# A change to a kernel

A Trainium2 kernel in Tile for eight cores. Each change is traced through the code before it is run; then its result is given, and at the end why.

## The inputs

The reference program's inputs, by name, type and shape, before any split over the cores:

~~~text
x: bfloat16 [64, 256, 256]
adj: bfloat16 [64, 256, 256]
L0_gnn_W_ioux: bfloat16 [512, 256]
L0_gnn_b_ioux: bfloat16 [512]
L0_gnn_W_iouh: bfloat16 [512, 256]
L0_gnn_b_iouh: bfloat16 [512]
L0_gnn_W_coux: bfloat16 [256, 256]
L0_gnn_b_coux: bfloat16 [256]
L0_gnn_W_couh: bfloat16 [256, 256]
L0_gnn_b_couh: bfloat16 [256]
L1_gnn_W: bfloat16 [256, 256]
L1_gnn_b: bfloat16 [256]
L2_gnn_Wv: bfloat16 [256, 256]
L2_gnn_bv: bfloat16 [256]
L2_gnn_Wk: bfloat16 [256, 256]
L2_gnn_bk: bfloat16 [256]
L2_gnn_Wq: bfloat16 [256, 256]
L2_gnn_bq: bfloat16 [256]
L2_gnn_Wo: bfloat16 [256, 256]
L2_gnn_bo: bfloat16 [256]
L3_gnn_Wq: bfloat16 [256, 256]
L3_gnn_bq: bfloat16 [256]
L3_gnn_Wk: bfloat16 [256, 256]
L3_gnn_bk: bfloat16 [256]
L3_gnn_Wv: bfloat16 [256, 256]
L3_gnn_bv: bfloat16 [256]
L3_gnn_Wo: bfloat16 [256, 256]
L3_gnn_bo: bfloat16 [256]
~~~

## The kernel

This version passes the check below. Lines that stand in the diff are not repeated here, as marked.

~~~python
# ... lines 1 to 4 stand in the diff
BF = mybir.dt.bfloat16
ALU = mybir.AluOpType
ACT = mybir.ActivationFunctionType
# ... lines 8 to 53 stand in the diff
                        pattern=[[-1, 128]], channel_multiplier=1)
        ones = cp.tile([128, 128], BF, name="ones")
        V.memset(ones[:], 1.0)
        warm = cp.tile([128, 1], BF, name="warm")
        S.activation(warm[:], ones[:, 0:1], ACT.Tanh)
        mhalf = cp.tile([128, 2], F32, name="mhalf")
        V.memset(mhalf[:], -0.5)
        e0 = cp.tile([128, 128], BF, name="e0")
# ... lines 62 to 74 stand in the diff
        for nm, ko in (("L0_gnn_W_coux", 2), ("L0_gnn_W_ioux", 4), ("L0_gnn_W_iouh", 4), ("L0_gnn_W_couh", 2),
                       ("L1_gnn_W", 2)):
            wnat[nm] = cp.tile([128, ko, 256], BF, name="n_" + nm)
        bt = cp.tile([128, 12], BF, name="bt")
        def ldb(b, ea, ex):
            ld(ea, ADJ[b][:], ins["adj"][b].rearrange("(c p) f -> p c f", p=128))
            ld(ex, X[b][:], ins["x"][b].rearrange("(c p) f -> p c f", p=128))
        ldb(0, nc.sync, nc.scalar)
        ldb(1, nc.sync, nc.scalar)
        ldw(nc.scalar, wnat["L0_gnn_W_coux"][:], "L0_gnn_W_coux")
        ldb(2, nc.sync, nc.sync)
        ldw(nc.scalar, wnat["L0_gnn_W_ioux"][:], "L0_gnn_W_ioux")
        ldb(3, nc.sync, nc.sync)
        for nm in ("L0_gnn_W_iouh", "L0_gnn_W_couh"):
            ldw(nc.scalar, wnat[nm][:], nm)
        for k, (nm, n) in enumerate((("L0_gnn_b_ioux", 4), ("L0_gnn_b_iouh", 4), ("L0_gnn_b_coux", 2),
                                     ("L0_gnn_b_couh", 2))):
            off = (0, 4, 8, 10)[k]
            ld(nc.scalar, bt[:, off:off + n], ins[nm].rearrange("(c p) -> p c", p=128))
        for b in range(4, 8):
            ldb(b, nc.sync, nc.sync)
        ldw(nc.sync, wnat["L1_gnn_W"][:], "L1_gnn_W")
        W = {}
        for nm in ("L2_gnn_Wv", "L2_gnn_Wk", "L2_gnn_Wq", "L2_gnn_Wo", "L3_gnn_Wv", "L3_gnn_Wk", "L3_gnn_Wq",
                   "L3_gnn_Wo"):
            W[nm] = cp.tile([128, 2, 256], BF, name="w_" + nm)
            ldw(nc.sync, W[nm][:], nm)
        b2 = cp.tile([128, 10], BF, name="b2")
        for k, nm in enumerate(("L2_gnn_bq", "L2_gnn_bk", "L3_gnn_bq", "L3_gnn_bk", "L3_gnn_bv")):
            ld(nc.sync, b2[:, 2 * k:2 * k + 2], ins[nm].rearrange("(c p) -> p c", p=128))
        for k, nm in enumerate(("L1_gnn_b", "L2_gnn_bv", "L2_gnn_bo", "L3_gnn_bo")):
            ld(nc.sync, brow[0:1, k, :], ins[nm].rearrange("(o f) -> o f", o=1))
        bg = cp.tile([128, 4], F32, name="bg")
        bc = cp.tile([128, 2], F32, name="bc")
        b2f = cp.tile([128, 10], F32, name="b2f")
        WT = {}
        for nm, src in wnat.items():
            WT[nm] = cp.tile([128, 2, src.shape[1] * 128], BF, name="t_" + nm)
        wgx, wgh = WT["L0_gnn_W_ioux"], WT["L0_gnn_W_iouh"]
        wcx, wch = WT["L0_gnn_W_coux"], WT["L0_gnn_W_couh"]
        w1 = WT["L1_gnn_W"]
        def wtrans(nm):
            src = wnat[nm]
            ko = src.shape[1]
            for k in range(2):
                p = ps([128, ko * 128], BF)
# ... lines 121 to 132 stand in the diff
        HT = [pp.tile([128, 2, 4, 128], BF, name=f"ht{g}") for g in range(2)]
        A0, LD, ADJTS, M01, RS, DIS, DCOL = [], [], [], [], [], [], []
        for b in range(8):
            A0.append(pp.tile([128, 2, 256], BF, name=f"a0{b}"))
            LD.append(pp.tile([128, 2, 128], BF, name=f"ld{b}"))
            ADJTS.append(pp.tile([128, 2, 256], BF, name=f"adjts{b}"))
            M01.append(pp.tile([128, 2, 256], BF, name=f"m01{b}"))
            RS.append(pp.tile([128, 256], BF, name=f"rs{b}"))
            DIS.append(pp.tile([128, 2], F32, name=f"dis{b}"))
        for k in range(2):
            DCOL.append(pp.tile([128, 2, 128], BF, name=f"dcol{k}"))
# ... lines 144 to 149 stand in the diff
            p = ps([128, 2, 256], BF)
            for j in range(2):
                for i in range(2):
# ... lines 153 to 159 stand in the diff
                    T.matmul(pd[:, i:i + 1], adjt[:, j, i * 128:(i + 1) * 128], ones[:, 0:1], start=(j == 0),
                             stop=(j == 1))
            dg = wp.tile([128, 2], F32, name="dg", bufs=4)
            V.tensor_scalar(dg[:], pd[:], 1e-30, None, ALU.max)
            nz = wp.tile([128, 2], F32, name="nz", bufs=4)
            V.tensor_scalar(nz[:], pd[:], 0.0, None, ALU.not_equal)
# ... lines 166 to 175 stand in the diff
                    T.transpose(p[:, d, c * 128:(c + 1) * 128], X[b][:, c, d * 128:(d + 1) * 128], ident[:])
            V.tensor_copy(XT[g][:, :, bi, :], p[:])
            pa = ps([128, 2, 256])
            for j in range(2):
                for i in range(2):
# ... lines 181 to 188 stand in the diff
                                pattern=[[-1, 128]], channel_multiplier=1)
            for c in range(2):
                blk = a0[:, c, c * 128:(c + 1) * 128]
                G.affine_select(out=ldt[:, c, :], in_=blk, compare_op=ALU.is_gt, fill=0.0, base=0,
                                pattern=[[1, 128]], channel_multiplier=-1)
            pu = ps([128, 2, 256])
            for c in range(2):
                for k in range(2):
                    T.matmul(pu[:, c, :], XT[g][:, k, bi, c * 128:(c + 1) * 128], wcx[:, k, :], start=(k == 0),
# ... lines 198 to 204 stand in the diff
                T.matmul(px[:, d, 0:128], X[b][:, 0, dd], udt[:, 0, :], start=True, stop=False)
                T.matmul(px[:, d, 0:128], X[b][:, 1, dd], a0[:, 1, 0:128], start=False, stop=True)
                T.matmul(px[:, d, 128:256], X[b][:, 1, dd], udt[:, 1, :], start=True, stop=True)
            S.copy(XP0[g][:, :, bi, :], px[:])
            pn = ps([128, 2, 256])
            T.matmul(pn[:, 0, :], udt[:, 0, :], X[b][:, 0, :], start=True, stop=False)
# ... lines 211 to 230 stand in the diff
                c, hf = divmod(t, 2)
                o64 = 64 * hf
                blk = slice(64 * t, 64 * t + 64)
                def gate_x(p, o0, wx):
                    for o in range(2):
                        oo = slice((o0 + o) * 128, (o0 + o + 1) * 128)
                        for k in range(2):
                            T.matmul(p[:, o, :], wx[:, k, oo], XT[g][:, k, :, blk], start=(o == 0 and k == 0),
                                     stop=False, skip_group_check=True)
                def gate_h(p, o0, wh, rhs, bias, scale):
                    s = lt((128, 2, 4, 64))
                    for o in range(2):
                        oo = slice((o0 + o) * 128, (o0 + o + 1) * 128)
                        for k in range(2):
                            T.matmul(p[:, o, :], wh[:, k, oo], rhs[:, k, :, :], start=False, stop=(k == 1),
                                     skip_group_check=True)
                        S.activation(s[:, o].rearrange("p b n -> p (b n)"), p[:, o, :], ACT.Tanh,
# ... lines 248 to 253 stand in the diff
                        b = 4 * g + bi
                        if c == 1:
                            T.matmul(xp[:, d, bi, :], H[g][:, bi, 0, dd], A0[b][:, 0, 128 + o64:128 + o64 + 64],
# ... lines 257 to 292 stand in the diff
        NVA = 4
        VA = [pp.tile([128, 2, 8, 33], BF, name=f"va{k}") for k in range(NVA)]
        for k in range(NVA):
            G.memset(VA[k][:], 1.0)
        def tail_consts():
            V.tensor_copy(b2f[:], b2[:])
            V.tensor_copy(b2v[:, :, 0:1], b2[:, 8:10].unsqueeze(2))
            pb = ps([128, 256])
            for k in range(2):
# ... lines 302 to 308 stand in the diff
            for c in range(2):
                V.bn_stats(st[:, c, :], y[:, c, :])
            for c in range(2):
                V.bn_aggr(mv[:, c, :], st[:, c, :])
# ... lines 313 to 319 stand in the diff
            return o
        def transpose_x(x):
            p = ps([128, 2, 256], BF)
            for d in range(2):
                for c in range(2):
                    T.transpose(p[:, d, c * 128:(c + 1) * 128], x[:, c, d * 128:(d + 1) * 128], ident[:])
            o = tt()
            V.tensor_copy(o[:], p[:])
            return o
        def tail(b):
# ... lines 330 to 338 stand in the diff
                    T.matmul(p[:, d, :], x1[:, j, d * 128:(d + 1) * 128], ADJTS[b][:, j, :], start=(j == 0),
# ... lines 340 to 364 stand in the diff
                for o in range(2):
                    for k in range(2):
                        T.matmul(p[:, o, :], W[w][:, k, o * 128:(o + 1) * 128], xt[:, k, :], start=(k == 0),
                                 stop=(k == 1))
                    S.activation(s[:, o, :], p[:, o, :], func, bias=b2f[:, bias + o:bias + o + 1])
# ... lines 370 to 395 stand in the diff
                S.activation(pr[:, i, :], sc[:, i, :], ACT.Exp, bias=nm_[:, i:i + 1], scale=-1.0,
                             accum_out=den[:, i:i + 1])
# ... lines 398 to 434 stand in the diff
                    T.matmul(p[:, c, :], xt[:, k, c * 128:(c + 1) * 128], W["L3_gnn_Wv"][:, k, :], start=(k == 0),
                             stop=(k == 1))
            va = VA[b % NVA]
# ... lines 438 to 444 stand in the diff
                        T.matmul(sps[h][:, j, :], k_[32 * h:32 * h + 32, hh, j * 128:(j + 1) * 128],
                                 q[32 * h:32 * h + 32, hh, :], start=True, stop=True)
                for h in range(4):
                    S.activation(pt[:, h], sps[h][:], ACT.Exp, scale=float(32 ** -0.5))
                for eng, h0, h1 in ((G, 0, 1 + hh), (V, 1 + hh, 4)):
# ... lines 450 to 458 stand in the diff
                    for j in range(2):
                        T.matmul(p[:, h, :], PR[h // 4][:, h % 4, j, i * 128:(i + 1) * 128], va[:, j, h, :],
                                 start=(j == 0), stop=(j == 1))
                rd = wp.tile([128, 8, 1], F32, name="rd", bufs=4)
# ... lines 463 to 500 stand in the diff
~~~

## The check

Each version is built for the chip and then run in the instruction-level simulator with its race detector on. The run must end, and the outputs must be finite and agree with the reference within bounds. A version can fail by a data race, a semaphore race, a deadlock, NaN or inf, wrong values, a read of memory that it has not written, or a refusal by the build. The simulator fills memory that was never written with NaN and refuses most reads of bytes that still belong to an earlier tile. Tile gives a tile its slot at its first write; tiles of one tag take their slots in the order in which the code first writes them, while other ready work may be reordered; a deadlock over slots is found when the kernel is built.

## Change 1, to the kernel above

~~~diff
--- before.py
+++ after.py
@@ -1,4 +1,3 @@
-import heapq
 import concourse.tile as tile
 from concourse import mybir
 F32 = mybir.dt.float32
@@ -8,46 +7,242 @@
 AX = mybir.AxisListType
 NEG = 9000000000000000.0
 GRP = [list(range(8))]
+class Buf:
+    def __init__(self, kind, shape, dtype, real=None, avail=0.0):
+        self.kind, self.shape, self.dtype, self.real, self.avail = kind, list(shape), dtype, real, avail
+        self.acc, self.left, self.slot = [], 0, None
+    def __getitem__(self, idx):
+        idx = idx if isinstance(idx, tuple) else (idx,)
+        box = []
+        for k, n in enumerate(self.shape):
+            s = idx[k] if k < len(idx) else slice(None)
+            box.append((s, s + 1) if isinstance(s, int) else s.indices(n)[:2])
+        return View(self, [("get", idx)], box)
+    def base(self):
+        if self.real is not None:
+            return self.real
+        ap = self.slot[:]
+        if self.kind == "ps" and self.dtype == BF:
+            ap = ap.bitcast(BF)
+        n = 1
+        for s in self.shape[1:]:
+            n *= s
+        ap = ap[:, 0:n]
+        if len(self.shape) > 2:
+            names = "abcd"[:len(self.shape) - 1]
+            ap = ap.rearrange("p (%s) -> p %s" % (" ".join(names), " ".join(names)),
+                              **dict(zip(names, self.shape[1:])))
+        return ap
+class View:
+    def __init__(self, buf, ops, box):
+        self.buf, self.ops, self.box = buf, ops, box
+    def _add(self, *op):
+        return View(self.buf, self.ops + [op], self.box)
+    def __getitem__(self, idx):
+        return self._add("get", idx)
+    def rearrange(self, *a, **k):
+        return self._add("call", "rearrange", a, k)
+    def unsqueeze(self, *a):
+        return self._add("call", "unsqueeze", a, {})
+    def broadcast_to(self, *a):
+        return self._add("call", "broadcast_to", a, {})
+    def ap(self):
+        x = self.buf.base()
+        for o in self.ops:
+            x = x[o[1]] if o[0] == "get" else getattr(x, o[1])(*o[2], **o[3])
+        return x
+    def free(self):
+        n = 1
+        for a, z in self.box[1:]:
+            n *= z - a
+        return n
+def overlap(x, y):
+    return all(a < d and c < b for (a, b), (c, d) in zip(x, y))
+class Op:
+    __slots__ = ("eng", "fn", "cost", "preds", "succs", "bufs", "prio", "npred", "ready", "end", "start", "views")
+class Plan:
+    def __init__(self, engines, slots):
+        self.eng, self.slots, self.ops, self.prio, self.gates = engines, slots, [], 0, []
+    def handle(self, e):
+        plan = self
+        class H:
+            def __getattr__(self, name):
+                return lambda *a, **k: plan.rec(e, name, a, k)
+        return H()
+    def rec(self, e, name, a, k):
+        out = k.get("out", a[0] if a else None)
+        writes = [out] + ([k["accum_out"]] if k.get("accum_out") is not None else [])
+        ins_ = [v for v in list(a) + list(k.values()) if isinstance(v, View) and all(v is not w for w in writes)]
+        if name == "tensor_tensor_reduce":
+            writes.append(a[-1])
+            ins_ = [v for v in ins_ if v is not a[-1]]
+        h = getattr(self.eng[e], name)
+        def fn():
+            h(*[x.ap() if isinstance(x, View) else x for x in a],
+              **{q: (x.ap() if isinstance(x, View) else x) for q, x in k.items()})
+        return self.add(e, fn, self.cost(e, name, a, k, out, ins_), ins_, writes)
+    def cost(self, e, name, a, k, out, ins_):
+        n = out.free()
+        if e == "T":
+            if name == "matmul":
+                kk = a[1].box[0]
+                return max(n * 0.507e-3, 0.033) / (4 if kk[1] - kk[0] == 32 else 1)
+            return 0.066
+        src = ins_[0].buf if ins_ else out.buf
+        psum = any(v.buf.kind == "ps" for v in ins_[:1]) or out.buf.kind == "ps"
+        ptr = sum(1 for v in ins_ if v.free() <= 2 and v is not ins_[0])
+        if e == "S":
+            return ((61 if psum else 112) + n) / 1200.0 + 0.093 * ptr
+        if e == "V":
+            allbf = all(v.buf.dtype == BF for v in ins_ if v.free() > 2) and out.buf.dtype == BF
+            if name in ("tensor_tensor", "tensor_add", "tensor_sub", "tensor_mul"):
+                acc = 2 if allbf and not any(v.buf.kind == "ps" for v in ins_) else 1
+            elif name == "tensor_scalar":
+                acc = 4 if allbf and not psum else 1
+            elif name == "tensor_copy":
+                acc = 2 if allbf else 1
+            else:
+                acc = 1
+            if name in ("bn_stats", "tensor_tensor_reduce", "tensor_reduce", "bn_aggr"):
+                n = ins_[0].free()
+            return (66 + n / acc) / 960.0 + 0.06 * ptr
+        if name == "tensor_tensor":
+            return 0.664 if n <= 2 else 0.089 + 2.26 * n / 1200.0 * (1.2 if out.buf.dtype != BF else 1)
+        return 0.09 + n / 1200.0
+    def add(self, e, fn, cost, reads, writes, extra=()):
+        o = Op()
+        o.eng, o.fn, o.cost, o.prio, o.views = e, fn, cost, (self.prio, len(self.ops)), None
+        preds = {}
+        i = len(self.ops)
+        def dep(j, lat):
+            if preds.get(j, -1) < lat:
+                preds[j] = lat
+        for v in reads:
+            for box, j, w in v.buf.acc:
+                if w and overlap(box, v.box):
+                    dep(j, 0.13 if self.ops[j].eng == e else 0.19)
+        for v in writes:
+            for box, j, w in v.buf.acc:
+                if overlap(box, v.box):
+                    dep(j, 0.0 if self.ops[j].eng == e else 0.12)
+        for v in reads:
+            v.buf.acc.append((v.box, i, False))
+        for v in writes:
+            v.buf.acc.append((v.box, i, True))
+        for j in self.gates + list(extra):
+            dep(j, 0.0)
+        o.bufs = []
+        o.ready = 0.0
+        for v in list(reads) + list(writes):
+            if v.buf not in o.bufs:
+                o.bufs.append(v.buf)
+                v.buf.left += 1
+            o.ready = max(o.ready, v.buf.avail)
+        o.preds, o.succs, o.npred, o.start, o.end = preds, [], len(preds), None, None
+        for j, lat in preds.items():
+            self.ops[j].succs.append((i, lat))
+        self.ops.append(o)
+        return i
+    def schedule(self):
+        ops, free_at = self.ops, {e: 0.0 for e in ("T", "S", "V", "G", "Q")}
+        slots = {k: [(0.0, n, s) for n, s in enumerate(v)] for k, v in self.slots.items()}
+        avail = {e: [] for e in free_at}
+        for i, o in enumerate(ops):
+            if o.npred == 0:
+                avail[o.eng].append(i)
+        order, left = [], len(ops)
+        while left:
+            best = None
+            for e, lst in avail.items():
+                cand = []
+                for i in lst:
+                    o = ops[i]
+                    t, need = max(o.ready, free_at[e]), {}
+                    for b in o.bufs:
+                        if b.real is None and b.slot is None:
+                            need[b.kind] = need.get(b.kind, 0) + 1
+                    ok = True
+                    for kind, n in need.items():
+                        fs = sorted(s[0] for s in slots[kind])
+                        if len(fs) < n:
+                            ok = False
+                            break
+                        t = max(t, fs[n - 1])
+                    if ok:
+                        cand.append((t, o.prio, i))
+                if cand:
+                    t0 = min(c[0] for c in cand)
+                    c = min((c for c in cand if c[0] <= t0 + 1e-9), key=lambda c: c[1])
+                    if best is None or (c[0], c[1]) < (best[0], best[1]):
+                        best = c
+            if best is None:
+                raise ValueError("no slot left: %d operations not placed %s %s" % (
+                    left, {k: len(v) for k, v in slots.items()},
+                    [(e, ops[i].prio, [b.kind for b in ops[i].bufs if b.real is None and b.slot is None])
+                     for e, lst in avail.items() for i in lst][:40]) + str({(id(b) % 9999, b.left, tuple(b.shape)): [
+                         (j, o.eng) for j, o in enumerate(ops) if b in o.bufs and o.start is None]
+                         for o in ops for b in o.bufs if b.kind == "ps" and b.slot is not None and b.left}))
+            t, _, i = best
+            o = ops[i]
+            for b in o.bufs:
+                if b.real is None and b.slot is None:
+                    fs = slots[b.kind]
+                    ok = [s for s in fs if s[0] <= t + 1e-9]
+                    s = min(ok)
+                    fs.remove(s)
+                    b.slot, b.sid = s[2], s[1]
+            o.start, o.end = t, t + o.cost
+            free_at[o.eng] = o.end
+            avail[o.eng].remove(i)
+            for j, lat in o.succs:
+                q = ops[j]
+                q.ready = max(q.ready, o.end + lat)
+                q.npred -= 1
+                if q.npred == 0:
+                    avail[q.eng].append(j)
+            for b in o.bufs:
+                b.left -= 1
+                b.last = max(getattr(b, "last", 0.0), o.end)
+                if b.left == 0 and b.real is None:
+                    slots[b.kind].append((b.last + 0.1, b.sid, b.slot))
+            order.append(i)
+            left -= 1
+        self.order = sorted(order, key=lambda i: (ops[i].start, order.index(i)) if False else ops[i].start)
+        return max(o.end for o in ops)
+    def emit(self):
+        for i in self.order:
+            self.ops[i].fn()
 def input_shard_spec():
     s = (("core_a", "core_b", "hbm"), None, None)
     return {"x": s, "adj": s}
 def kernel(tc, ins, outs):
     nc = tc.nc
     out = outs[0]
-    V, S, T, G = nc.vector, nc.scalar, nc.tensor, nc.gpsimd
     every = [nc.dram_tensor(f"every{b}", [8, 128, 512], BF) for b in range(8)]
     with (
-        tc.sbuf_pool(name="const", bufs=1) as cp,
-        tc.sbuf_pool(name="pers", bufs=1) as pp,
-        tc.sbuf_pool(name="work", bufs=2) as wp,
-        tc.sbuf_pool(name="tiles", bufs=30) as tp,
-        tc.sbuf_pool(name="ltiles", bufs=16) as lp,
-        tc.sbuf_pool(name="ftiles", bufs=6) as fp,
-        tc.sbuf_pool(name="ptiles", bufs=5) as ptp,
-        tc.psum_pool(name="ps", bufs=8) as psp,
+        tc.sbuf_pool(name="const", bufs=1) as cpool,
+        tc.psum_pool(name="ps", bufs=1) as pspool,
     ):
+        slots = {}
+        for kind, n, width, dt in (("t", 29, 512, BF), ("l", 14, 512, BF), ("f", 6, 512, F32), ("pt", 5, 2048, BF),
+                                   ("h", 6, 256, BF)):
+            slots[kind] = [cpool.tile([128, width], dt, name=f"slot_{kind}{k}") for k in range(n)]
+        slots["ps"] = [pspool.tile([128, 512], F32, name=f"bank{k}") for k in range(8)]
+        plan = Plan({"V": nc.vector, "S": nc.scalar, "T": nc.tensor, "G": nc.gpsimd}, slots)
+        V, S, T, G = (plan.handle(e) for e in "VSTG")
+        seq = [0]
+        class cp:
+            @staticmethod
+            def tile(shape, dt, name, bufs=0):
+                seq[0] += 1
+                return Buf("real", shape, dt, real=cpool.tile(list(shape), dt, name=f"{name}_{seq[0]}"))
+        pp = wp = cp
         def ps(shape, dt=F32):
-            return psp.tile(shape, dt, name="ps", tag="ps")
+            return Buf("ps", shape, dt)
         def tt(shape=(128, 2, 256)):
-            return tp.tile(list(shape), BF, name="t", tag="t")
+            return Buf("t", shape, BF)
         def lt(shape=(128, 2, 256)):
-            return lp.tile(list(shape), BF, name="l", tag="l")
-        def run(items):
-            heap, n = [], 0
-            for st, gen, fol in items:
-                heapq.heappush(heap, (st, n, gen, fol))
-                n += 1
-            while heap:
-                t, _, gen, fol = heapq.heappop(heap)
-                try:
-                    dt = next(gen)
-                except StopIteration:
-                    for d, g_, f_ in fol:
-                        heapq.heappush(heap, (t + d, n, g_, f_))
-                        n += 1
-                    continue
-                heapq.heappush(heap, (t + dt, n, gen, fol))
-                n += 1
+            return Buf("l", shape, BF)
         ident = cp.tile([128, 128], BF, name="ident")
         G.memset(ident[:], 1.0)
         G.affine_select(out=ident[:], in_=ident[:], compare_op=ALU.is_equal, fill=0.0, base=0,
@@ -62,13 +257,16 @@
         V.memset(e0[:], 0.0)
         V.memset(e0[0:1, :], 1.0)
         brow = cp.tile([128, 4, 256], BF, name="brow")
-        G.memset(brow[:], 0.0)
+        nc.gpsimd.memset(brow.real[:], 0.0)
         X, ADJ = [], []
         for b in range(8):
             X.append(pp.tile([128, 2, 256], BF, name=f"x{b}"))
             ADJ.append(pp.tile([128, 2, 256], BF, name=f"adj{b}"))
+        arrive = [2.0]
         def ld(eng, dst, src):
-            eng.dma_start(out=dst, in_=src)
+            eng.dma_start(out=dst.ap(), in_=src)
+            arrive[0] += 0.42 if dst.free() >= 256 else 0.15
+            dst.buf.avail = arrive[0]
         def ldw(eng, dst, nm):
             ld(eng, dst, ins[nm].rearrange("(c p) f -> p c f", p=128))
         wnat = {}
@@ -121,12 +319,10 @@
                 for o in range(ko):
                     T.transpose(p[:, o * 128:(o + 1) * 128], src[:, o, k * 128:(k + 1) * 128], ident[:])
                 V.tensor_copy(WT[nm][:, k, :], p[:])
-                yield 0.5
         def gate_bias():
             V.tensor_add(bg[:], bt[:, 0:4], bt[:, 4:8])
             V.tensor_scalar(bg[:], bg[:], 0.5, None, ALU.mult)
             V.tensor_add(bc[:], bt[:, 8:10], bt[:, 10:12])
-            yield 1
         XT = [pp.tile([128, 2, 4, 256], BF, name=f"xt{g}") for g in range(2)]
         XP0 = [pp.tile([128, 2, 4, 256], BF, name=f"xp0{g}") for g in range(2)]
         H = [pp.tile([128, 4, 2, 256], BF, name=f"h{g}") for g in range(2)]
@@ -144,6 +340,7 @@
         for g in range(2):
             G.memset(HT[g][:], 0.0)
             G.memset(DCOL[g][:], 0.0)
+        hready = []
         def prep(b):
             g, bi = divmod(b, 4)
             a0, ldt, adjts, m01, rs, dis = A0[b], LD[b], ADJTS[b], M01[b], RS[b], DIS[b]
@@ -153,7 +350,6 @@
                     T.transpose(p[:, j, i * 128:(i + 1) * 128], ADJ[b][:, i, j * 128:(j + 1) * 128], ident[:])
             adjt = lt()
             S.copy(adjt[:], p[:])
-            yield 1.5
             pd = ps([128, 2])
             for i in range(2):
                 for j in range(2):
@@ -166,10 +362,9 @@
             dinv = wp.tile([128, 2], F32, name="dinv", bufs=4)
             V.reciprocal(dinv[:], dg[:])
             V.tensor_mul(dinv[:], dinv[:], nz[:])
-            diag = wp.tile([128, 2, 128], BF, name="diag", bufs=3)
+            diag = Buf("h", [128, 2, 128], BF)
             for i in range(2):
                 V.tensor_scalar(diag[:, i, :], ident[:], dinv[:, i:i + 1], None, ALU.mult)
-            yield 1.5
             p = ps([128, 2, 256], BF)
             for d in range(2):
                 for c in range(2):
@@ -181,8 +376,7 @@
                     T.matmul(pa[:, j, i * 128:(i + 1) * 128], adjt[:, i, j * 128:(j + 1) * 128], diag[:, i, :],
                              start=True, stop=True)
             S.copy(a0[:], pa[:])
-            yield 1.5
-            udt = wp.tile([128, 2, 128], BF, name="ud", bufs=4)
+            udt = Buf("h", [128, 2, 128], BF)
             for c in range(2):
                 blk = a0[:, c, c * 128:(c + 1) * 128]
                 G.affine_select(out=udt[:, c, :], in_=blk, compare_op=ALU.is_ge, fill=0.0, base=0,
@@ -198,7 +392,6 @@
                              stop=(k == 1))
             th = lt()
             S.activation(th[:], pu[:], ACT.Tanh, scale=0.5)
-            yield 1.5
             px = ps([128, 2, 256])
             for d in range(2):
                 dd = slice(d * 128, (d + 1) * 128)
@@ -211,20 +404,18 @@
             T.matmul(pn[:, 0, :], a0[:, 1, 0:128], X[b][:, 1, :], start=False, stop=True)
             T.matmul(pn[:, 1, :], udt[:, 1, :], X[b][:, 1, :], start=True, stop=True)
             V.scalar_tensor_tensor(H[g][:, bi, :, :], pn[:], 0.5, th[:], ALU.mult, ALU.add)
-            yield 6
+            hready.append(len(plan.ops) - 1)
             G.tensor_tensor(dis[:], dg[:], mhalf[:], ALU.pow)
             G.tensor_tensor(dis[:], dis[:], nz[:], ALU.mult)
             V.tensor_scalar(m01[:], adjt[:], 0.0, None, ALU.is_gt)
             for j in range(2):
                 V.tensor_scalar(adjts[:, j, :], adjt[:, j, :], dis[:, j:j + 1], None, ALU.mult)
-            yield 2
             dcol = DCOL[b % 2]
             V.tensor_copy(dcol[:, :, 0:1], dis[:].unsqueeze(2))
             pr = ps([128, 256])
             for j in range(2):
                 T.matmul(pr[:], dcol[:, j, :], adjt[:, j, :], start=(j == 0), stop=(j == 1))
             S.copy(rs[:], pr[:])
-            yield 1
         def l0(g):
             for ph in range(8):
                 t = ph // 2
@@ -248,6 +439,8 @@
                                      bias=bias[:, o0 + o:o0 + o + 1], scale=scale)
                     return s
                 xp = ps([128, 2, 4, 64])
+                first = len(plan.ops)
+                plan.gates = hready[4 * g:4 * g + 4] if ph == 0 else [cfirst]
                 for d in range(2):
                     dd = slice(d * 128, (d + 1) * 128)
                     for bi in range(4):
@@ -257,36 +450,42 @@
                                      start=True, stop=False)
                         T.matmul(xp[:, d, bi, :], H[g][:, bi, c, dd], LD[b][:, c, o64:o64 + 64], start=(c == 0),
                                  stop=True)
+                plan.gates = []
                 xps = lt((128, 2, 4, 64))
                 V.tensor_add(xps[:], xp[:], XP0[g][:, :, :, blk])
                 pr_ = ps([128, 2, 256])
+                plan.gates = [first] + ([trfirst] if ph else [])
+                first = len(plan.ops)
                 gate_x(pr_, 0, wgx)
-                yield 1.9
+                plan.gates = []
                 r = gate_h(pr_, 0, wgh, xps, bg, 0.5)
                 V.tensor_scalar(r[:], r[:], 0.5, 0.5, ALU.mult, ALU.add)
                 q = lt((128, 2, 4, 64))
                 V.tensor_mul(q[:], r[:], xps[:])
-                yield 1.6
                 pz = ps([128, 2, 256])
+                plan.gates = [first]
+                first = len(plan.ops)
                 gate_x(pz, 2, wgx)
+                plan.gates = []
                 z = gate_h(pz, 2, wgh, xps, bg, 0.5)
                 V.tensor_scalar(z[:], z[:], 0.5, 0.5, ALU.mult, ALU.add)
                 pc = ps([128, 2, 256])
+                plan.gates = [first]
+                cfirst = len(plan.ops)
                 gate_x(pc, 0, wcx)
-                yield 1.2
+                plan.gates = []
                 hc = gate_h(pc, 0, wch, q, bc, 1.0)
                 dd_ = lt((128, 2, 4, 64))
                 V.tensor_sub(dd_[:], xps[:], hc[:])
                 V.tensor_mul(dd_[:], dd_[:], z[:])
                 V.tensor_add(HT[g][:, :, :, o64:o64 + 64], dd_[:], hc[:])
-                yield 2.6
                 p = ps([128, 4, 256], BF)
+                trfirst = len(plan.ops)
                 for bi in range(4):
                     for d in range(2):
                         T.transpose(p[:, bi, d * 128:(d + 1) * 128], HT[g][:, d, bi, :], ident[:])
                 S.copy(H[g][o64:o64 + 64, 0:2, c, :], p[o64:o64 + 64, 0:2, :])
                 V.tensor_copy(H[g][o64:o64 + 64, 2:4, c, :], p[o64:o64 + 64, 2:4, :])
-                yield 1.7
         bo3 = cp.tile([128, 256], BF, name="bo3")
         b2v = cp.tile([128, 2, 128], BF, name="b2v")
         G.memset(b2v[:], 0.0)
@@ -302,7 +501,6 @@
                 T.matmul(pb[:], b2v[:, k, :], W["L3_gnn_Wo"][:, k, :], start=(k == 0), stop=False)
             T.matmul(pb[:], e0[:], brow[:, 3, :], start=False, stop=True)
             V.tensor_copy(bo3[:], pb[:])
-            yield 1
         def layernorm(y):
             st = wp.tile([128, 2, 6], F32, name="st", bufs=6)
             mv = wp.tile([128, 2, 2], F32, name="mv", bufs=6)
@@ -313,7 +511,6 @@
             rstd = wp.tile([128, 2], F32, name="rstd", bufs=6)
             G.tensor_scalar(rstd[:], mv[:, :, 1], 1e-5, None, ALU.add)
             G.tensor_tensor(rstd[:], rstd[:], mhalf[:], ALU.pow)
-            yield 2.2
             o = tt()
             for c in range(2):
                 V.tensor_scalar(o[:, c, :], y[:, c, :], mv[:, c, 0:1], rstd[:, c:c + 1], ALU.subtract, ALU.mult)
@@ -330,9 +527,7 @@
             g, bi = divmod(b, 4)
             y = tt()
             G.tensor_tensor(y[:], X[b][:], H[g][:, bi], ALU.add)
-            yield 1.2
-            x1 = yield from layernorm(y)
-            yield 1
+            x1 = layernorm(y)
             p = ps([128, 2, 256])
             for d in range(2):
                 for j in range(2):
@@ -340,25 +535,21 @@
                              stop=(j == 1))
             axt = tt()
             S.copy(axt[:], p[:])
-            mneg = fp.tile([128, 2, 256], F32, name="f", tag="f")
+            mneg = Buf("f", [128, 2, 256], F32)
             G.tensor_scalar(mneg[:], ADJ[b][:], -1.0, NEG, ALU.add, ALU.mult)
-            yield 1.6
             p = ps([128, 2, 256])
             for i in range(2):
                 ii = slice(i * 128, (i + 1) * 128)
-                T.matmul(p[:, i, :], RS[b][:, ii], brow[:, 0, :], start=True, stop=False)
                 for k in range(2):
-                    T.matmul(p[:, i, :], axt[:, k, ii], w1[:, k, :], start=False, stop=(k == 1))
+                    T.matmul(p[:, i, :], axt[:, k, ii], w1[:, k, :], start=(k == 0), stop=False)
+                T.matmul(p[:, i, :], RS[b][:, ii], brow[:, 0, :], start=False, stop=True)
             t = tt()
             for i in range(2):
                 S.activation(t[:, i, :], p[:, i, :], ACT.Relu, scale=DIS[b][:, i:i + 1])
             y = tt()
             G.tensor_tensor(y[:], t[:], x1[:], ALU.add)
-            yield 3
-            x2 = yield from layernorm(y)
-            yield 1
+            x2 = layernorm(y)
             xt = transpose_x(x2)
-            yield 1.2
             def proj_T(w, bias, func):
                 p = ps([128, 2, 256])
                 s = tt()
@@ -370,26 +561,24 @@
                 return s
             q = proj_T("L2_gnn_Wq", 0, ACT.Relu)
             k_ = proj_T("L2_gnn_Wk", 2, ACT.Relu)
-            yield 2
-            p = ps([128, 2, 256])
-            for c in range(2):
-                T.matmul(p[:, c, :], e0[:], brow[:, 1, :], start=True, stop=False)
+            p = ps([128, 2, 256])
+            for c in range(2):
                 for k in range(2):
-                    T.matmul(p[:, c, :], xt[:, k, c * 128:(c + 1) * 128], W["L2_gnn_Wv"][:, k, :], start=False,
-                             stop=(k == 1))
+                    T.matmul(p[:, c, :], xt[:, k, c * 128:(c + 1) * 128], W["L2_gnn_Wv"][:, k, :], start=(k == 0),
+                             stop=False)
+                T.matmul(p[:, c, :], e0[:], brow[:, 1, :], start=False, stop=True)
             v = tt()
             S.activation(v[:], p[:], ACT.Relu)
             p = ps([128, 2, 256])
             for i in range(2):
                 for k in range(2):
                     T.matmul(p[:, i, :], q[:, k, i * 128:(i + 1) * 128], k_[:, k, :], start=(k == 0), stop=(k == 1))
-            sc = fp.tile([128, 2, 256], F32, name="f", tag="f")
+            sc = Buf("f", [128, 2, 256], F32)
             V.tensor_mul(sc[:], p[:], ADJ[b][:])
             nm_ = wp.tile([128, 2], F32, name="nm", bufs=4)
             for i in range(2):
                 V.tensor_tensor_reduce(sc[:, i, :], sc[:, i, :], mneg[:, i, :], -1.0, 3e38, ALU.add, ALU.min,
                                        nm_[:, i:i + 1])
-            yield 2.5
             den = wp.tile([128, 2], F32, name="den", bufs=4)
             pr = tt()
             for i in range(2):
@@ -398,37 +587,30 @@
             V.reciprocal(den[:], den[:])
             for i in range(2):
                 V.tensor_scalar(pr[:, i, :], pr[:, i, :], den[:, i:i + 1], None, ALU.mult)
-            yield 1.8
             p = ps([128, 2, 256], BF)
             for j in range(2):
                 for i in range(2):
                     T.transpose(p[:, j, i * 128:(i + 1) * 128], pr[:, i, j * 128:(j + 1) * 128], ident[:])
             prt = tt()
             V.tensor_copy(prt[:], p[:])
-            yield 1.2
             p = ps([128, 2, 256])
             for d in range(2):
                 for j in range(2):
                     T.matmul(p[:, d, :], v[:, j, d * 128:(d + 1) * 128], prt[:, j, :], start=(j == 0), stop=(j == 1))
             at = tt()
             S.copy(at[:], p[:])
-            yield 1.6
-            p = ps([128, 2, 256])
-            for i in range(2):
-                T.matmul(p[:, i, :], e0[:], brow[:, 2, :], start=True, stop=False)
+            p = ps([128, 2, 256])
+            for i in range(2):
                 for k in range(2):
-                    T.matmul(p[:, i, :], at[:, k, i * 128:(i + 1) * 128], W["L2_gnn_Wo"][:, k, :], start=False,
-                             stop=(k == 1))
+                    T.matmul(p[:, i, :], at[:, k, i * 128:(i + 1) * 128], W["L2_gnn_Wo"][:, k, :], start=(k == 0),
+                             stop=False)
+                T.matmul(p[:, i, :], e0[:], brow[:, 2, :], start=False, stop=True)
             y = tt()
             V.scalar_tensor_tensor(y[:], p[:], 0.0, x2[:], ALU.max, ALU.add)
-            yield 2
-            x3 = yield from layernorm(y)
-            yield 1
+            x3 = layernorm(y)
             xt = transpose_x(x3)
-            yield 1.2
             q = proj_T("L3_gnn_Wq", 4, ACT.Identity)
             k_ = proj_T("L3_gnn_Wk", 6, ACT.Identity)
-            yield 2
             p = ps([128, 2, 256])
             for c in range(2):
                 for k in range(2):
@@ -438,7 +620,7 @@
             V.tensor_copy(va[:, :, :, 0:32], p[:].rearrange("p c (h e) -> p c h e", h=8))
             PR = []
             for hh in range(2):
-                pt = ptp.tile([128, 4, 2, 256], BF, name="pt", tag="pt")
+                pt = Buf("pt", [128, 4, 2, 256], BF)
                 sps = [ps([128, 2, 256]) for _ in range(4)]
                 for j in range(2):
                     for h in range(4):
@@ -450,9 +632,7 @@
                     eng.tensor_tensor(pt[:, h0:h1], pt[:, h0:h1],
                                       M01[b][:].unsqueeze(1).broadcast_to([128, h1 - h0, 2, 256]), ALU.mult)
                 PR.append(pt)
-                yield 2.5
             on = tt()
-            yield 1.5
             for i in range(2):
                 p = ps([128, 8, 33])
                 for h in range(8):
@@ -463,38 +643,51 @@
                 V.reciprocal(rd[:], p[:, :, 32:33])
                 V.tensor_mul(on[:, i, :].rearrange("p (h e) -> p h e", h=8), p[:, :, 0:32],
                              rd[:].broadcast_to([128, 8, 32]))
-            yield 2
             ot = transpose_x(on)
-            yield 1.2
-            p = ps([128, 2, 256])
-            for i in range(2):
-                T.matmul(p[:, i, :], e0[:], bo3[:], start=True, stop=False)
+            p = ps([128, 2, 256])
+            for i in range(2):
                 for k in range(2):
-                    T.matmul(p[:, i, :], ot[:, k, i * 128:(i + 1) * 128], W["L3_gnn_Wo"][:, k, :], start=False,
-                             stop=(k == 1))
+                    T.matmul(p[:, i, :], ot[:, k, i * 128:(i + 1) * 128], W["L3_gnn_Wo"][:, k, :], start=(k == 0),
+                             stop=False)
+                T.matmul(p[:, i, :], e0[:], bo3[:], start=False, stop=True)
             y = tt()
             V.tensor_add(y[:], p[:], x3[:])
-            yield 1.5
-            x4 = yield from layernorm(y)
-            with tc.collective(replica_groups=GRP, shared_outs=[every[b][:]], sems=1) as cc:
-                (recv,) = cc.sems
-                inc = cc.remote_dma_broadcast_einops(every[b][:], x4[:].rearrange("p c f -> p (c f)"),
-                                                     remote_sem=recv, repeat="R p f -> S R p f")
-                cc.wait_inc(recv, inc, acquire=[every[b][:]])
-            dst = out[:].rearrange("(r b) (c p) f -> b c r p f", b=8, p=128)
-            for c in range(2):
-                nc.sync.dma_start(out=dst[b, c], in_=every[b][:, :, c * 256:(c + 1) * 256])
-            yield 1
-        def chain(*gs):
-            for g_ in gs:
-                yield from g_
-        STEP = 11.0
-        items = [(0.5 * b, prep(b), []) for b in range(4)]
-        items += [(1.4, wtrans("L0_gnn_W_coux"), [])]
-        items += [(3.0, chain(wtrans("L0_gnn_W_ioux"), wtrans("L0_gnn_W_iouh"), wtrans("L0_gnn_W_couh"),
-                              gate_bias()), [])]
-        items += [(10.0, l0(0), [(STEP * k, tail(k), []) for k in range(4)])]
-        items += [(10.0 + 2 * k, prep(4 + k), []) for k in range(4)]
-        items += [(24.0, l0(1), [(4 * STEP + STEP * k, tail(4 + k), []) for k in range(4)])]
-        items += [(30.0, chain(wtrans("L1_gnn_W"), tail_consts()), [])]
-        run(items)
+            x4 = layernorm(y)
+            def send():
+                with tc.collective(replica_groups=GRP, shared_outs=[every[b][:]], sems=1) as cc:
+                    (recv,) = cc.sems
+                    inc = cc.remote_dma_broadcast_einops(every[b][:], x4[:].ap().rearrange("p c f -> p (c f)"),
+                                                         remote_sem=recv, repeat="R p f -> S R p f")
+                    cc.wait_inc(recv, inc, acquire=[every[b][:]])
+                dst = out[:].rearrange("(r b) (c p) f -> b c r p f", b=8, p=128)
+                for c in range(2):
+                    nc.sync.dma_start(out=dst[b, c], in_=every[b][:, :, c * 256:(c + 1) * 256])
+            plan.add("G", send, 0.3, [x4[:]], [])
+        plan.prio = 0
+        for b in range(4):
+            prep(b)
+            if b == 0:
+                wtrans("L0_gnn_W_coux")
+        for nm in ("L0_gnn_W_ioux", "L0_gnn_W_iouh", "L0_gnn_W_couh"):
+            wtrans(nm)
+        gate_bias()
+        plan.prio = 1
+        l0(0)
+        plan.prio = 2
+        for b in range(4, 8):
+            prep(b)
+        plan.prio = 3
+        l0(1)
+        plan.prio = 4
+        wtrans("L1_gnn_W")
+        tail_consts()
+        last = []
+        for b in range(8):
+            plan.prio = 5 + b
+            plan.gates = [last[b - 4]] if b >= 4 else []
+            tail(b)
+            last.append(len(plan.ops) - 1)
+        print("estimate", plan.schedule())
+        with tc.manual_schedule(engines={mybir.EngineType.PE, mybir.EngineType.Activation, mybir.EngineType.DVE,
+                                         mybir.EngineType.Pool}):
+            plan.emit()
~~~

### Trace

1. Hunks in order.
- `heapq` goes. `Buf`, `View`, `Op` and `Plan` arrive: symbolic buffers, a box per access, and a list scheduler over T, S, V, G.
- The pools become fixed tiles: 29 `slot_t`, 14 `slot_l`, 6 `slot_f`, 5 `slot_pt`, 6 `slot_h`, and 8 `bank` tiles of 128×512 fp32. `V, S, T, G` become recording handles, and `wp` and `pp` become `cp`.
- `brow` is zeroed directly through `nc.gpsimd`. `ld` issues DMAs at once and stores an estimated arrival.
- The `yield`s go from every generator. `diag` and `udt` use kind `h`. `hready` is added.
- `l0` gains gates `first`, `cfirst` and `trfirst`.
- In `tail`, bias matmuls (`RS`, `e0`/`brow`, `e0`/`bo3`) move from first to last in their groups.
- The broadcast becomes the planned operation `send`. The items list becomes direct calls with `plan.prio`. `plan.emit()` runs under `tc.manual_schedule` for PE, Activation, DVE and Pool.

2. New names and space. `diag` and `udt` are [128,2,128] bf16, 256 elements, which equals the `h` width. `pt` is 4·2·256 = 2048, which equals its width. A BF16 PSUM buffer [128,4,256] is 1024 elements, and a 512-fp32 bank bitcast to BF16 holds 1024. Slots cost 29 + 14 + 12 + 20 + 3 = 78 KiB per partition against 30 + 16 + 12 + 20 before. The per-call `wp` tiles are small, so space is no concern.

3. Do slot reuses lose an ordering? A slot returns with `slots[b.kind].append((b.last + 0.1, ...))` only when `b.left == 0`, so the next owner starts after every user of the old one. `emit` issues in `start` order, and both owners access the same real tile, whose hazards Tile orders with semaphores. A wrong time estimate costs only waiting. The reuse closes there.

4. Are all reads preceded by writes? `rec` collects views from `a` and `k`, with `accum_out` and the last argument of `tensor_tensor_reduce` counted as writes. `add` makes a read depend on every overlapping earlier write. DMA inputs and the `brow` memset are issued before `emit`. `send` lists `x4[:]` as read. No missing writer appears.

5. Do gates have valid numbers? At ph 0 the gate is `hready[4*g:4*g+4]`, filled by four `prep` calls before each `l0`. `cfirst` and `trfirst` are set in ph 0 and first used in ph 1. `last[b - 4]` exists from b = 4. These close.

6. What does the planner know of PSUM accumulation? For writes: `if overlap(box, v.box): dep(j, ...)`. Two matmuls to different columns of one bank have disjoint boxes and get no edge. The Trainium skill's PSUM page says a start matmul clears the written bits over the whole 2 KiB bank for the quadrants written, and a later non-start matmul overwrites where the bit is clear. So the order of groups inside one bank matters, and nothing in `add` expresses it. Only the tie-break by `prio` may keep groups whole.

7. Where all operands of a group arrive together, does the tie-break hold? The x1 projection reads `axt`, written by one `S.copy`. After i=0,k=0 ends, i=0,k=1 is ready at the same instant as i=1,k=0 (same-engine write latency 0.0) and has the lower index, so it is taken. The moved bias matmul chains behind k=1. With `e0` first, both biases could have started early; placed last, they cannot. The `pn` groups read `a0`, which was complete before `udt`, so they stay whole as well.

8. What if the second matmul of a group has a later operand? Take `xp` in `l0`, a bank of [2,4,64] fp32 = 512 columns holding eight groups. For c = 1, each group is a matmul reading `H[g][:, bi, 0, dd]` and `A0` with `start=True, stop=False`, followed by `H[g][:, bi, c, dd]` and `LD` with `start=(c == 0)`, which is False.

First trips, ph 0 to 3: t = 0, 1, c = 0. Each group is a single start-and-stop matmul, so order is harmless.

Middle trip, ph 4: t = 2, c = 1. The first matmuls read H half 0, last written by the ph 3 copies; the second read half 1, written in `prep`. The starts wait for the copies while half 1 is already valid, so each second is ready when its first ends, and the pairs likely stay together.

9. ph 5: t = 2 again, c = 1. The first matmuls still read half 0, final since ph 3. The second read H half 1 over all partitions, which includes the ph 4 copies `S.copy(H[o64:o64+64, 0:2, c, :], ...)` and `V.tensor_copy(H[o64:o64+64, 2:4, c, :], ...)`. The gate is `plan.gates = ... [cfirst]`, the first `gate_x(pc, ...)` matmul of ph 4. After it ph 4 still has `gate_h`, its Tanh, three vector operations, eight transposes and the copies. The eight starts therefore become ready long before any second matmul.

10. Does anything hold the starts back? A bank is needed: `xp` takes one at its first matmul, and the other seven starts share it. The T choice is `t0 = min(c[0] for c in cand)`, so a ready start is taken rather than leaving T idle for H. The seconds cannot come until after the copies plus 0.19 or more. Unless T or the banks stay full throughout that span, the emitted order is eight starts and then eight accumulating matmuls.

11. Effect: start 2 clears the bits of start 1's columns in all four quadrants, and so on through start 8. Only group 8 keeps its bits. The other seven `LD` matmuls overwrite, and the `A0` contribution vanishes from `xp`. The same holds in ph 6 and in the last trip, ph 7 (t = 3), for both g. On a chip `xps` would be finite but wrong and would feed the gates, H and every output. Semaphores do not help, since PE runs the emitted order.

12. Does Tile restore the order? The emission is inside `tc.manual_schedule(engines={mybir.EngineType.PE, ...`, so traced order is the intended order, and Tile sees starts first. No printed line groups them.

13. Remaining places. The scores `p[:, i, :]` read `q[:, k]` and `k_[:, k, :]`, and `k_` is written per `o` by separate activations of about 0.36 µs. i=1,k=0 (0.13 µs after i=0,k=0) is ready before i=0,k=1, so half the contraction may be lost there. `pu` with `wcx[:, k, :]` written per k has the same exposure for early batches. `gate_x` is safe: its only start is the lowest index, and every other matmul adds or overwrites correctly by bits.

14. Weighing. Slots, gates and first reads close. The group interleaving in `xp` at ph 5 to 7 is near certain, and the scores add a second instance. `skip_group_check` on `gate_x` shows that some group check exists, and `xp` does not skip it; what that check tests is not printed. The printed lines lead to finite wrong sums, so the forecast is wrong values.

Verdict before the run: it gives wrong values (chance of passing: 14 in 100).

### Result

The version read memory that it had not written, or went out of bounds.

~~~text
concourse.bass_interp.WorkerFailure: Worker process crashed during simulation: 1 (exit code 1), 2 (exit code 1), 3 (exit code 1), 4 (exit code 1), 5 (exit code 1), 6 (exit code 1), 7 (exit code 1), 8 (exit code 1)
Worker 1 raised RuntimeError: Attempt to read data for sbuf tensor t_L0_gnn_W_coux_41_251 (id: 106) accessed memory that's uninitialized
(The other workers' errors are in this exception's `raised`, and on stderr.)
~~~

## Trying a fix

The message says that worker 1 read never-written bytes of `t_L0_gnn_W_coux_41_251`; its name holds the tile that `WT["L0_gnn_W_coux"]` creates, alias `wcx`. `prep(0)` records `pu` matmuls that read `wcx[:, k, :]`. The change calls `wtrans("L0_gnn_W_coux")` only after it, under `if b == 0:`. `add` draws edges only to accesses already recorded, so those reads get none, and the copy even gets a write-after-read edge behind them. A repair must record the writer first; moving the call before the loop does that. The other printed weight and constant writers precede their readers. The same slip, an order needed but not drawn, stands where groups share one fp32 bank (steps 6, 9 and 11): a start can enter another open group. An edge between TensorE writes of one buffer in `add` covers `xp`, `pu` and the scores together.

~~~diff
--- before.py
+++ after.py
@@ -124,5 +124,5 @@
         for v in writes:
             for box, j, w in v.buf.acc:
-                if overlap(box, v.box):
+                if overlap(box, v.box) or (w and e == self.ops[j].eng == "T" and v.buf.dtype == F32):
                     dep(j, 0.0 if self.ops[j].eng == e else 0.12)
         for v in reads:
@@ -665,8 +665,7 @@
             plan.add("G", send, 0.3, [x4[:]], [])
         plan.prio = 0
+        wtrans("L0_gnn_W_coux")
         for b in range(4):
             prep(b)
-            if b == 0:
-                wtrans("L0_gnn_W_coux")
         for nm in ("L0_gnn_W_ioux", "L0_gnn_W_iouh", "L0_gnn_W_couh"):
             wtrans(nm)
~~~

The `pu` matmuls now follow both copies into `wcx`, and each fp32 bank receives its matmuls in recorded order, so no start clears an open group. All new edges point backwards in recording order and make no cycle. The main risk is the slot search: with other times, banks held by the `on` groups could leave none for `sps`, and `schedule` would raise. Left-out lines could hide a further fault. A pass is more likely than not. Chance of passing: 72 in 100.

The patched version passed the check.

The run confirms that the message is gone and the schedule is found; the patched version was not run on a chip. The moved call cures the unwritten read. The new edge in `add`, not tested alone and so not proven, closes the bank interleaving. It also orders matmuls that need no order, such as the complete start-and-stop ones in `sps`, and gives up the planner's freedom there. BF16 transposes stay unchained, harmlessly, since none accumulates.

## Why change 1 failed

The deciding rule comes from the planner's code: a recorded read waits only for writes recorded earlier, and a write recorded later must wait for that read. Before the change the `yield`s protected these lines: `prep(0)` reached `pu` at 4.5, after three waits of 1.5, while `wtrans` started at 1.4 and made its second copy at 1.9.

A chip would be harmed as well. The issue order is the code's own, so batch 0 would multiply by whatever SBUF held; this was not run.

The trace in hindsight. Step 4 went wrong: "No missing writer appears." It cited the rule that a read depends on every overlapping earlier write but never checked that the writer of `wcx` was recorded earlier. Step 1 passed over the new call order, and step 13 named `pu` and `wcx` only for a timing exposure. The printed `if b == 0:` under `prep(b)` was enough to show the reversal.

The second fault, groups interleaved in one bank (steps 6 to 13), is left possible by `add`, but no run shows it: the first run stopped at the unwritten read, and the patched version has an edge against it. Step 14's ranking put that possible fault first and missed the certain one; its "first reads close" repeats the error of step 4.

To carry over. When interleaved generators become straight-line recording with dependencies found from earlier records, check for each read of a shared buffer that every write whose value it needs, part by part, is recorded before it in the new call order. A read recorded before such a write gets no edge from it, and that write is even forced behind the read.
